# Filler matmuls on the tensor engine during the setup and first batch of a DiT block kernel

A Trainium2 kernel in raw Bass, reviewed for correctness before it was run.

## The reference

~~~python
import numpy as np
import jax
import jax.numpy as jnp
def _softmax(x, axis=-1):
    return jax.nn.softmax(x, axis=axis)
def _gelu(x):
    return jax.nn.gelu(x, approximate=True)
def _silu(x):
    return jax.nn.silu(x)
def _sigmoid(x):
    return jax.nn.sigmoid(x)
def _layernorm(x, axis=-1, eps=1e-05):
    m = jnp.mean(x, axis=axis, keepdims=True)
    v = jnp.var(x, axis=axis, keepdims=True)
    return (x - m) / jnp.sqrt(v + eps)
def _scatter_add(tgt, idx, src, axis=0):
    return tgt.at[idx].add(src)
def _segment_sum(src, seg, n):
    return jax.ops.segment_sum(src, seg, n)
kernel_name = 'mk_cond_seq_d1_seqx_r4_6c8ee7'
def setup_inputs(seed: int=0):
    np.random.seed(seed)
    _w = jnp.asarray
    def _rec_inputs():
        import jax
        import jax.numpy as jnp
        _rk = jax.random.key(seed)
        x = 1.648e-05 + 1 * jax.random.normal(jax.random.fold_in(_rk, 1), (32, 256, 288), jnp.float32)
        _lenS = 256 - jax.random.randint(jax.random.fold_in(_rk, 7), (32,), 0, max(1, 256 // 4) + 1, jnp.int32)
        _lenS2 = 256 - jax.random.randint(jax.random.fold_in(_rk, 8), (32,), 0, max(1, 256 // 4) + 1, jnp.int32)
        cond_1152 = 0.00914911 + 1.00357 * jax.random.normal(jax.random.fold_in(_rk, 11), (32, 288), jnp.float32)
        return (x, cond_1152)
    x, cond_1152 = _rec_inputs()
    def _L0_cond_setup():
        import jax, jax.numpy as jnp
        import numpy as np
        B, L, C = (8, 256, 288)
        H = 16
        D = C // H
        FF = int(C * 4.0)
        EPS = 1e-06
        def _layernorm(x):
            mu = jnp.mean(x, axis=-1, keepdims=True)
            var = jnp.mean(jnp.square(x - mu), axis=-1, keepdims=True)
            return (x - mu) * jax.lax.rsqrt(var + EPS)
        def _modulate(x, shift, scale):
            return x * (1.0 + scale) + shift
        def _attention(h, W_qkv, b_qkv, W_proj, b_proj):
            b, l, c = h.shape
            qkv = h @ W_qkv + b_qkv
            qkv = qkv.reshape(b, l, 3, H, D)
            q, k, v = (qkv[:, :, 0], qkv[:, :, 1], qkv[:, :, 2])
            scale = D ** (-0.5)
            scores = jnp.einsum('blhd,bmhd->bhlm', q * scale, k)
            attn = jax.nn.softmax(scores, axis=-1)
            o = jnp.einsum('bhlm,bmhd->blhd', attn, v).reshape(b, l, c)
            return o @ W_proj + b_proj
        key = jax.random.key(seed)
        ks = jax.random.split(key, 12)
        s = 0.02
        return {'x': jax.random.normal(ks[0], (B, L, C), jnp.float32), 'c': jax.random.normal(ks[1], (B, 1, C), jnp.float32), 'W_qkv': jax.random.normal(ks[2], (C, 3 * C), jnp.float32) * s, 'b_qkv': jnp.zeros((3 * C,), jnp.float32), 'W_proj': jax.random.normal(ks[3], (C, C), jnp.float32) * s, 'b_proj': jnp.zeros((C,), jnp.float32), 'W_fc1': jax.random.normal(ks[4], (C, FF), jnp.float32) * s, 'b_fc1': jnp.zeros((FF,), jnp.float32), 'W_fc2': jax.random.normal(ks[5], (FF, C), jnp.float32) * s, 'b_fc2': jnp.zeros((C,), jnp.float32), 'W_ada': jax.random.normal(ks[6], (C, 6 * C), jnp.float32) * s, 'b_ada': jnp.zeros((6 * C,), jnp.float32)}
    _L0_cond_all = _L0_cond_setup()
    _L0_cond_in = {k: v for k, v in _L0_cond_all.items() if k in ('W_qkv', 'b_qkv', 'W_proj', 'b_proj', 'W_fc1', 'b_fc1', 'W_fc2', 'b_fc2', 'W_ada', 'b_ada')}
    del _L0_cond_all
    return {'x': x, 'cond_1152': cond_1152, 'L0_cond_W_qkv': _L0_cond_in['W_qkv'], 'L0_cond_b_qkv': _L0_cond_in['b_qkv'], 'L0_cond_W_proj': _L0_cond_in['W_proj'], 'L0_cond_b_proj': _L0_cond_in['b_proj'], 'L0_cond_W_fc1': _L0_cond_in['W_fc1'], 'L0_cond_b_fc1': _L0_cond_in['b_fc1'], 'L0_cond_W_fc2': _L0_cond_in['W_fc2'], 'L0_cond_b_fc2': _L0_cond_in['b_fc2'], 'L0_cond_W_ada': _L0_cond_in['W_ada'], 'L0_cond_b_ada': _L0_cond_in['b_ada']}
def reference(x, cond_1152, L0_cond_W_qkv, L0_cond_b_qkv, L0_cond_W_proj, L0_cond_b_proj, L0_cond_W_fc1, L0_cond_b_fc1, L0_cond_W_fc2, L0_cond_b_fc2, L0_cond_W_ada, L0_cond_b_ada):
    import jax
    import jax.numpy as jnp
    def _L0_cond_ref(x, c, W_qkv, b_qkv, W_proj, b_proj, W_fc1, b_fc1, W_fc2, b_fc2, W_ada, b_ada):
        import jax, jax.numpy as jnp
        import numpy as np
        B, L, C = (8, 256, 288)
        H = 16
        D = C // H
        FF = int(C * 4.0)
        EPS = 1e-06
        def _layernorm(x):
            mu = jnp.mean(x, axis=-1, keepdims=True)
            var = jnp.mean(jnp.square(x - mu), axis=-1, keepdims=True)
            return (x - mu) * jax.lax.rsqrt(var + EPS)
        def _modulate(x, shift, scale):
            return x * (1.0 + scale) + shift
        def _attention(h, W_qkv, b_qkv, W_proj, b_proj):
            b, l, c = h.shape
            qkv = h @ W_qkv + b_qkv
            qkv = qkv.reshape(b, l, 3, H, D)
            q, k, v = (qkv[:, :, 0], qkv[:, :, 1], qkv[:, :, 2])
            scale = D ** (-0.5)
            scores = jnp.einsum('blhd,bmhd->bhlm', q * scale, k)
            attn = jax.nn.softmax(scores, axis=-1)
            o = jnp.einsum('bhlm,bmhd->blhd', attn, v).reshape(b, l, c)
            return o @ W_proj + b_proj
        ada = jax.nn.silu(c) @ W_ada + b_ada
        shift_msa, scale_msa, gate_msa, shift_mlp, scale_mlp, gate_mlp = jnp.split(ada, 6, axis=-1)
        h = _modulate(_layernorm(x), shift_msa, scale_msa)
        x = x + gate_msa * _attention(h, W_qkv, b_qkv, W_proj, b_proj)
        h = _modulate(_layernorm(x), shift_mlp, scale_mlp)
        mlp = jax.nn.gelu(h @ W_fc1 + b_fc1, approximate=True) @ W_fc2 + b_fc2
        x = x + gate_mlp * mlp
        return x
    x = _L0_cond_ref(x, cond_1152[:, None, :], L0_cond_W_qkv, L0_cond_b_qkv, L0_cond_W_proj, L0_cond_b_proj, L0_cond_W_fc1, L0_cond_b_fc1, L0_cond_W_fc2, L0_cond_b_fc2, L0_cond_W_ada, L0_cond_b_ada)
    return x
_drawn_inputs = setup_inputs
def setup_inputs(seed=0):
    import zlib
    import numpy as np
    out = dict(_drawn_inputs(seed))
    spreads = {'L0_cond_b_qkv': (0.0, 0.8),
     'L0_cond_b_proj': (0.0, 0.36),
     'L0_cond_b_fc1': (0.0, 0.8),
     'L0_cond_b_fc2': (0.0, 0.362),
     'L0_cond_b_ada': (0.0, 0.397)}
    factors = {'L0_cond_W_qkv': 8.0, 'L0_cond_W_proj': 5.523}
    for name, (base, spread) in spreads.items():
        noise = np.random.default_rng([zlib.crc32(name.encode()), seed]).standard_normal(out[name].shape)
        drawn = base * np.exp(spread * noise) if base else spread * noise
        out[name] = jnp.asarray(drawn.astype(out[name].dtype))
    for name, factor in factors.items():
        out[name] = (out[name] * factor).astype(out[name].dtype)
    return out
~~~

## The kernel before

This version passed the check below.

Parts that the change does not touch are left out, as marked.

~~~python
import math
from contextlib import ExitStack
import concourse.bass as bass
from concourse import mybir
from concourse.alu_op_type import AluOpType as ALU
F32 = mybir.dt.float32
F32R = mybir.dt.float32r
ACT = mybir.ActivationFunctionType
AX = mybir.AxisListType
B, L, C = 32, 256, 288
H = 16
D = C // H
FF = 4 * C
EPS = 1e-6
P = 128
NT = L // P
REM = C - 2 * P
KR = 3 * REM
CX = C + 2 * REM
KRB = KR + 2
PAIRS = H // 2
QUADS = H // 4
KS = 3 * D
KH = 2 * KS
KM = KH + 2
VB = 32
NF = FF // P
FU = (NF + 1) // 2
FC2_PARTS = 3
NV = 4
SCALE = float(D) ** -0.5
HALVES = 2
HP = PAIRS // HALVES
SLOTS = 3
QK = 2 * C
QK_TILES = (QK + P - 1) // P
QK_PARTS = (QK_TILES + 1) // 2
HALF_ROWS = QK // HALVES
GROUPS = 4
MXW = 64 + 4 * GROUPS
READS = 8
X_USES = 2 + QK_PARTS + NT
USE_QK, USE_V = 2, 2 + QK_PARTS
A_USES = 2 + NT + 2 + 3
USE_PROJ, USE_LT, USE_FC1 = 2, 2 + NT, 4 + NT
B_USES = 2 + NT
USE_FC2 = 2
TURN_USES = 2 * QUADS
PE_ORDER = [
# ... lines 50 to 57 left out
ACT_ORDER = [
# ... lines 59 to 64 left out
DVE_ORDER = [
# ... lines 66 to 73 left out
POOL_ORDER = [
# ... lines 75 to 78 left out
SYNC_ORDER = [
# ... lines 80 to 85 left out
]
def wait(eng, sem, value):
    if value > 0:
        eng.wait_ge(sem, value)
# ... lines 90 to 96 left out
def dit_block(nc, x, cond, w_qkv, b_qkv, w_proj, b_proj, w_fc1, b_fc1, w_fc2, b_fc2, w_ada, b_ada, out, gates_dram,
              qk_dram):
    with ExitStack() as ctx:
        def sb(name, shape, dt=F32):
            return ctx.enter_context(nc.sbuf_tensor(name, shape, dt))
        def sem(name):
            return ctx.enter_context(nc.semaphore(name))
        def sems(name, n):
            return [sem(f"{name}{i}") for i in range(n)]
        def bank(name, shape=(P, 512)):
            return ctx.enter_context(nc.psum_tensor(name, list(shape), F32))
        score_bank = [bank(f"score_bank{i}") for i in range(2)]
        st_bank = bank("st_bank", (P, 2, NT, L))
        turn_bank = bank("turn_bank")
        mt_ps = score_bank[1][:, 0:NT * P]
        x_bank = bank("x_bank")
        a_bank = bank("a_bank")
# ... lines 114 to 121 left out
        w2, w2_raw = sb_twice("w2", [P, 2, NF, C])
        ident = sb("ident", [P, P])
        minus_lo = sb("minus_lo", [P, 1])
        mhalf = sb("mhalf", [P, NT])
# ... lines 126 to 159 left out
        xl3 = sb("xl3", [P, 2, L], F32R)
        xr3 = sb("xr3", [P, L], F32R)
        gh, gh_raw = sb_twice("gh", [P, NF * L])
        gl, g = sb_twice("gl", [P, NF * L])
        consts = sem("consts")
        iota_step = sem("iota_step")
        w_hi = sem("w_hi")
        minus_step = sem("minus_step")
        w_split = sem("w_split")
        c_loaded = sem("c_loaded")
        ada_first = sem("ada_first")
        ada_rest = sem("ada_rest")
        b_fc2_loaded = sem("b_fc2_loaded")
        ada_exp = sem("ada_exp")
        silu_step = sem("silu_step")
        ada_turned = sem("ada_turned")
        ada_sT = sem("ada_sT")
        ada_mod = sem("ada_mod")
        ada_gate = sem("ada_gate")
        gates_ready = sem("gates_ready")
        mod_ready = sem("mod_ready")
        gates_stored = sem("gates_stored")
        x_loaded = sems("x_loaded", 2)
        ln1_dve = sem("ln1_dve")
        rstd1 = sem("rstd1")
        mod1_set = sem("mod1_set")
        x_full = sem("x_full")
        x_drained = sem("x_drained")
        x1_hi = sem("x1_hi")
        x1_lo = sem("x1_lo")
        x1_rem = sem("x1_rem")
        qk_hi = sem("qk_hi")
        qk_stored = sems("qk_stored", QK_TILES)
        qk_rows = sems("qk_rows", SLOTS)
        s_full = sems("s_full", 2)
        s_max = sems("s_max", 2)
        mt_full = sem("mt_full")
        mt_drained = sem("mt_drained")
        mx_rows = sems("mx_rows", 2)
        st_full = sem("st_full")
        e_ready = sem("e_ready")
        turn_full = sem("turn_full")
        turn_drained = sem("turn_drained")
        recip = sem("recip")
        o_ready = sem("o_ready")
        o_hi = sem("o_hi")
        gate_loaded = sems("gate_loaded", 2)
        res_loaded = sems("res_loaded", 2)
        a_full = sem("a_full")
        a_drained = sem("a_drained")
        b_full = sem("b_full")
        b_drained = sem("b_drained")
        proj_added = sem("proj_added")
        fc2_added = sem("fc2_added")
        ln2_dve = sem("ln2_dve")
        biased = sem("biased")
        rstd2 = sem("rstd2")
        mod2_set = sem("mod2_set")
        x3_hi = sem("x3_hi")
        x3_lo = sem("x3_lo")
        x3_rem = sem("x3_rem")
        g_hi = sem("g_hi")
        g_lo = sem("g_lo")
        stored = sems("stored", 2)
        passed = sem("passed")
        loads, at = [], 0
        for w, bias, dst, raw, n in ((w_qkv, b_qkv, wq, wq_raw, 3 * C), (w_proj, b_proj, wp, wp_raw, C),
                                     (w_fc1, b_fc1, w1, w1_raw, FF)):
            for k in range(2):
                loads.append(("full", w, None, raw[:, 2 + k, :], dst[:, k, :], dst[:, 2 + k, :], n, k))
            loads.append(("rem", w, bias, g[0:KRB, at:at + n], dst[0:KRB, 4, :], None, n, 2))
            at += n
        for f in range(0, NF, 3):
            raw, hi, lo = (v.rearrange("p f c -> p (f c)")
                           for v in (w2_raw[:, 1, f:f + 3, :], w2[:, 0, f:f + 3, :], w2[:, 1, f:f + 3, :]))
            loads.append(("fc2", w_fc2, None, raw, hi, lo, 3 * C, f))
        N_FIRST = 3
        w_loaded = sems("w_loaded", len(loads))
        K_ROWS = [(0, P), (P, P), (2 * P, REM)]
        e_flat = e[:, :, :, :, :].rearrange("p a b c d -> p (a b c d)")
        w_ada_sb = [e_flat[:, 0:6 * C], e_flat[:, 6 * C:12 * C], gh_raw[0:REM + 1, 0:6 * C]]
        ADA_FIRST = 2 * C
        c_in, c_exp = x1[0:B, 0, 0, :], x1[0:B, 0, 1, :]
        c_sig, c_silu = tmp[0:B, 0, :], tmp[0:B, 1, :]
        sT = onat[:, 0, 0:3 * B].rearrange("p (k b) -> p k b", k=3)
        MOD_OF = [0, 1, 3, 4]
        gate_of = {2: a_bank, 5: b_bank}
        mod_of = {0: turn_bank[:, 0:2 * 3 * B],
                  1: st_bank[:, 0, :, :].rearrange("p u l -> p (u l)")[:, 0:2 * 3 * B]}
        mod_of = {n: ps.rearrange("p (v c b) -> p v c b", v=2, c=3) for n, ps in mod_of.items()}
        gate_val = gate[0:B, 1, :, :]
        b_fc2_row = e_flat[0:B, 12 * C:13 * C]
        MX_SET, KL_SET, QL_SET, VE_SET = 1, 2, [3, 5, 6], 4
        def products(xh, xl, xr, w):
            return [(xh[:, 0, :], w[:, 0, :]), (xh[:, 1, :], w[:, 1, :]), (xh[:, 0, :], w[:, 2, :]),
                    (xh[:, 1, :], w[:, 3, :]), (xl[:, 0, :], w[:, 0, :]), (xl[:, 1, :], w[:, 1, :]),
                    (xr[0:KRB, :], w[0:KRB, 4, :])]
        def qk_tiles(n):
            tiles = range(2 * n, min(2 * n + 2, QK_TILES))
            rows = min(P, QK - 2 * n * P)
            return tiles, rows, x_bank[0:rows, 0:len(tiles) * L].rearrange("p (c l) -> p c l", l=L)
        def half_use(b, half):
            u = b * HALVES + half
            return u % SLOTS, u // SLOTS
        def fc1_use(b, n):
            if n % 2:
                return b_bank, b_full, b_drained, B_USES * b + n // 2
            return a_bank, a_full, a_drained, A_USES * b + USE_FC1 + n // 2
        block = ctx.enter_context(nc.Block())
        @block.sync
        def _(sp):
            sp.dma_start(c_in, cond).then_inc(c_loaded, 16)
            def load_ada(cols, done):
                for k, (r0, nr) in enumerate(K_ROWS):
                    sp.dma_start(w_ada_sb[k][0:nr, cols], w_ada[r0:r0 + nr, cols]).then_inc(done, 16)
            load_ada(slice(0, ADA_FIRST), ada_first)
            sp.dma_start(w_ada_sb[2][REM:REM + 1, :], b_ada.rearrange("(a c) -> a c", a=1)).then_inc(ada_first, 16)
            def load_weights(i):
                kind, w, bias, to, _hi, _lo, n, k = loads[i]
                if kind == "full":
                    sp.dma_start(to, w[k * P:(k + 1) * P, :]).then_inc(w_loaded[i], 16)
                elif kind == "rem":
                    for r in range(3):
                        sp.dma_start(to[REM * r:REM * (r + 1), :], w[2 * P:C, :]).then_inc(w_loaded[i], 16)
                    for r in range(2):
                        sp.dma_start(to[KR + r:KR + r + 1, :], bias.rearrange("(a n) -> a n", a=1)
                                     ).then_inc(w_loaded[i], 16)
                else:
                    sp.dma_start(to.rearrange("p (f c) -> p f c", f=3),
                                 w[k * P:(k + 3) * P, :].rearrange("(f p) c -> p f c", p=P)).then_inc(w_loaded[i], 16)
            def fetch_x(b):
                wait(sp, ln1_dve, 4 * b - 4)
                sp.dma_start(xin[:, b % 2], x[b].rearrange("(p t) c -> p t c", t=NT)).then_inc(x_loaded[b % 2], 16)
            def ln1_stats(b, _):
                if b >= 2:
                    fetch_x(b)
            def res(b, _):
                if b == 0:
                    sp.wait_ge(gates_ready, 3)
                    sp.dma_start(gates_dram, gate_val).then_inc(gates_stored, 16)
                    sp.wait_ge(gates_stored, 16)
                wait(sp, stored[b % 2], 16 * (b // 2))
                sp.dma_start(x1[:, b % 2], x[b].rearrange("(p t) c -> p t c", t=NT)).then_inc(res_loaded[b % 2], 16)
                sp.dma_start(gate[:, b % 2], gates_dram[b].unsqueeze(0).broadcast_to([P, 3, C])
                             ).then_inc(gate_loaded[b % 2], 16)
            def qkw(b, c):
                sp.wait_ge(x_drained, X_USES * b + USE_QK + c // 2 + 1)
                if c == 0 and b >= 2:
                    for half in range(HALVES):
                        slot, use = half_use(b - 2, half)
                        sp.wait_ge(qk_rows[slot], 16 * 3 * 4 * (use + 1))
                rows = min(P, QK - c * P)
                sp.dma_start(qk_dram[b % 2, :, c * P:c * P + rows, :].rearrange("s c l -> c s l"),
                             qst[0:rows, c, :, :].bitcast(F32)).then_inc(qk_stored[c], 16)
            def qkr(b, n):
                half, w, i, r = n // 12, n // 6 % 2, n // 3 % 2, n % 3
                slot, use = half_use(b, half)
                if n % 12 == 0:
                    for c in range(0, 3) if half == 0 else range(2, QK_TILES):
                        sp.wait_ge(qk_stored[c], 16 * (b + 1))
                    if use == 0:
                        sp.wait_ge(consts, QL_SET[slot])
                    else:
                        before = b * HALVES + half - SLOTS
                        sp.wait_ge(st_full, PAIRS * (before // HALVES) + HP * (before % HALVES + 1))
                part = ((0, 0, 1), (0, 1, 0))[w][r]
                c0 = half * HALF_ROWS + (w * 2 + i) * D * HP
                rows = slice(KS * i + D * r, KS * i + D * (r + 1))
                to = ql[rows, slot, i, :, :] if w == 0 else kl[rows, slot, :, :]
                sp.dma_start(to.rearrange("p j l -> p (j l)").bitcast(F32),
                             qk_dram[b % 2, part, c0:c0 + D * HP, :].rearrange("(d j) l -> d (j l)", j=HP)
                             ).then_inc(qk_rows[slot], 16)
            def mx_out(b, gr):
                sp.wait_ge(mt_drained, GROUPS * b + gr + 1)
                slot, _use = half_use(b, gr // 2)
                j0 = 2 * (gr % 2)
                for i in range(2):
                    sp.dma_start(ql[KH + i:KH + i + 1, slot, i, j0:j0 + 2, :].bitcast(F32),
                                 mxs[64 + 2 * i:66 + 2 * i, gr % 2, :].bitcast(F32)).then_inc(mx_rows[gr % 2], 16)
            def store(b, _):
                sp.wait_ge(fc2_added, NT * (b + 1))
                sp.dma_start(out[b].rearrange("(p t) c -> p t c", t=NT), x1[:, b % 2]).then_inc(stored[b % 2], 16)
            fetch_x(0)
            for i in range(N_FIRST):
                load_weights(i)
            load_ada(slice(ADA_FIRST, 6 * C), ada_rest)
            fetch_x(1)
            sp.dma_start(b_fc2_row, b_fc2.rearrange("(a c) -> a c", a=1).broadcast_to([B, C])).then_inc(b_fc2_loaded, 16)
            for i in range(N_FIRST, len(loads)):
                load_weights(i)
            run(SYNC_ORDER, {"ln1_stats": ln1_stats, "res": res, "qkw": qkw, "qkr": qkr, "mx": mx_out, "store": store})
            for i in range(2):
                sp.wait_ge(stored[i], 16 * (B // 2))
        @block.tensor
        def _(pe):
            pe.wait_ge(iota_step, 2)
            pe.wait_ge(silu_step, 3)
            for k, (r0, nr) in enumerate(K_ROWS):
                last = nc.tensor.transpose(b_bank[0:nr, k * B:(k + 1) * B], c_silu[:, r0:r0 + nr], ident[0:B, 0:B])
            last.then_inc(ada_turned, 1)
            pe.wait_ge(ada_sT, 1)
            def mod_columns(n):
                for i in range(2):
                    c0 = MOD_OF[2 * n + i] * C
                    for c in range(3):
                        for k, (_r, nr) in enumerate(K_ROWS):
                            rows = nr + (k == 2)
                            for r in range(1 if c < 2 else 3):
                                to = mod_of[n][:, i, c, :] if c < 2 else mod_of[n][REM * r:REM * (r + 1), i, c, :]
                                cols = slice(c0 + c * P, min(c0 + (c + 1) * P, c0 + C))
                                last = nc.tensor.matmul(to, w_ada_sb[k][0:rows, cols], sT[0:rows, k, :],
                                                        start=(k == 0), stop=(k == 2))
                last.then_inc(ada_mod, 1)
            def gate_rows(v, k):
                rows = K_ROWS[k][1] + (k == 2)
                last = nc.tensor.matmul(gate_of[v][0:B, 0:C], sT[0:rows, k, :], w_ada_sb[k][0:rows, v * C:(v + 1) * C],
                                        start=(k == 0), stop=(k == 2))
                if k == 2:
                    last.then_inc(ada_gate, 1)
            pe.wait_ge(ada_first, 16 * 4)
            mod_columns(0)
            def turn_x(bank, xn_, n):
                for t in range(NT):
                    if n == 0:
                        for c in range(2):
                            last = nc.tensor.transpose(bank[:, c * L + t * P:c * L + (t + 1) * P],
                                                       xn_[:, t, c * P:(c + 1) * P], ident[:, :])
                    else:
                        last = nc.tensor.transpose(bank[0:KR, t * P:(t + 1) * P], xn_[:, t, 2 * P:CX],
                                                   ident[:, :])
                return last
            def xt(b, n):
                pe.wait_ge(ln1_dve, 4 * b + 4)
                wait(pe, x_drained, X_USES * b + n)
                turn_x(x_bank, xn, n).then_inc(x_full, 1)
            def qk(b, n):
                if b == 0:
                    pe.wait_ge(w_split, 3)
                pe.wait_ge(x1_lo, b + 1)
                pe.wait_ge(x1_rem, b + 1)
                pe.wait_ge(x_drained, X_USES * b + USE_QK + n)
                tiles, _rows, _ps = qk_tiles(n)
                for k, c in enumerate(tiles):
                    pr = products(xh1, xl1, xr1, wq)
                    for i, (xa, wa) in enumerate(pr):
                        last = nc.tensor.matmul(x_bank[:, k * L:(k + 1) * L], wa[:, c * P:(c + 1) * P], xa,
                                                start=(i == 0), stop=(i == len(pr) - 1))
                last.then_inc(x_full, 1)
                if b == 0 and n == 0:
                    pe.wait_ge(ada_rest, 16 * 3)
                    mod_columns(1)
                elif b == 0:
                    gate_rows(2, n - 1)
            def v(b, t):
                pe.wait_ge(x_drained, X_USES * b + USE_V + t)
                pr = products(xh1, xl1, xr1, wq)
                for i, (xa, wa) in enumerate(pr):
                    last = nc.tensor.matmul(x_bank[:, 0:C], xa[:, t * P:(t + 1) * P], wa[:, QK:QK + C],
                                            start=(i == 0), stop=(i == len(pr) - 1))
                last.then_inc(x_full, 1)
                if b == 0 and t == 0:
                    gate_rows(2, 2)
                elif b == 0:
                    for k in range(3):
                        gate_rows(5, k)
            def s(b, j):
                slot, use = half_use(b, j // HP)
                if j % HP == 0:
                    pe.wait_ge(qk_rows[slot], 16 * 3 * 4 * (use + 1))
                if b == 0 and j == 0:
                    pe.wait_ge(consts, VE_SET)
                for i in range(2):
                    wait(pe, s_max[i], PAIRS * b + j)
                    if i == 1 and j % 2 == 0:
                        wait(pe, mt_drained, GROUPS * b + j // 2)
                    for t in range(NT):
                        last = nc.tensor.matmul(score_bank[i][:, t * L:(t + 1) * L],
                                                ql[0:KH, slot, i, j % HP, t * P:(t + 1) * P], kl[0:KH, slot, j % HP, :],
                                                start=True, stop=True)
                    last.then_inc(s_full[i], 1)
            def mt(b, gr):
                for i in range(2):
                    pe.wait_ge(s_max[i], PAIRS * b + 2 * gr + 2)
                for t in range(NT):
                    last = nc.tensor.transpose(mt_ps[0:68, t * P:(t + 1) * P],
                                               mx[:, b % 2, t, 4 * gr:4 * gr + 68], ident[:, :])
                last.then_inc(mt_full, 1)
            def st(b, j):
                slot, _use = half_use(b, j // HP)
                gr = j // 2
                if j % 2 == 0:
                    pe.wait_ge(mx_rows[gr % 2], 32 * (2 * b + gr // 2 + 1))
                if b == 0 and j == 0:
                    pe.wait_ge(gates_ready, 3)
                    pe.wait_ge(mod_ready, 2)
                wait(pe, e_ready, PAIRS * b + j)
                for i in range(2):
                    for u in range(NT):
                        last = nc.tensor.matmul(st_bank[:, i, u, :], kl[0:KM, slot, j % HP, u * P:(u + 1) * P],
                                                ql[0:KM, slot, i, j % HP, :], start=True, stop=True)
                last.then_inc(st_full, 1)
            def pv(b, q):
                pe.wait_ge(e_ready, PAIRS * b + 2 * q + 2)
                if q == 0:
                    pe.wait_ge(x_drained, X_USES * (b + 1))
                wait(pe, turn_drained, TURN_USES * b + 2 * q)
                for u in range(NT):
                    for c in range(4):
                        last = nc.tensor.matmul(turn_bank[VB * c:VB * (c + 1), 0:L], ve[:, b % 2, u, 4 * q + c, :],
                                                e[:, 2 * (q % 2) + c // 2, c % 2, u, :],
                                                start=(u == 0), stop=(u == NT - 1))
                last.then_inc(turn_full, 1)
            def on(b, q):
                pe.wait_ge(turn_drained, TURN_USES * b + 2 * q + 1)
                for t in range(NT):
                    last = nc.tensor.transpose(turn_bank[:, t * P:(t + 1) * P], ots[:, t * P:(t + 1) * P], ident[:, :])
                last.then_inc(turn_full, 1)
            def ot(b, n):
                pe.wait_ge(o_ready, b + 1)
                wait(pe, a_drained, A_USES * b + n)
                turn_x(a_bank, onat, n).then_inc(a_full, 1)
            def proj(b, t):
                if b == 0:
                    pe.wait_ge(w_split, 6)
                pe.wait_ge(a_drained, A_USES * b + USE_PROJ + t)
                pr = products(xh3, xl3, xr3, wp)
                for i, (xa, wa) in enumerate(pr):
                    last = nc.tensor.matmul(a_bank[:, 0:C], xa[:, t * P:(t + 1) * P], wa,
                                            start=(i == 0), stop=(i == len(pr) - 1))
                last.then_inc(a_full, 1)
            def lt(b, n):
                pe.wait_ge(ln2_dve, 4 * b + 4)
                pe.wait_ge(a_drained, A_USES * b + USE_LT + n)
                turn_x(a_bank, xn2, n).then_inc(a_full, 1)
            def fc1(b, n):
                if b == 0:
                    pe.wait_ge(w_split, 9)
                pe.wait_ge(x3_lo, b + 1)
                pe.wait_ge(x3_rem, b + 1)
                bank, full, drained, use = fc1_use(b, n)
                wait(pe, drained, use)
                for f in range(2 * n, min(2 * n + 2, NF)):
                    pr = products(xh3, xl3, xr3, w1)
                    for i, (xa, wa) in enumerate(pr):
                        last = nc.tensor.matmul(bank[:, (f % 2) * L:(f % 2 + 1) * L], wa[:, f * P:(f + 1) * P], xa,
                                                start=(i == 0), stop=(i == len(pr) - 1))
                last.then_inc(full, 1)
            def fc2(b, n):
                t, part = n // FC2_PARTS, n % FC2_PARTS
                if part == 0:
                    if b == 0:
                        pe.wait_ge(w_split, len(loads))
                    pe.wait_ge(b_drained, B_USES * b + USE_FC2 + t)
                last_f = (part + 1) * NF // FC2_PARTS - 1
                pe.wait_ge(g_lo, FU * b + last_f // 2 + 1)
                for f in range(part * NF // FC2_PARTS, last_f + 1):
                    cols = slice(f * L + t * P, f * L + (t + 1) * P)
                    nc.tensor.matmul(b_bank[:, 0:C], gh[:, cols], w2[:, 0, f, :], start=(f == 0), stop=False)
                    nc.tensor.matmul(b_bank[:, 0:C], gh[:, cols], w2[:, 1, f, :], start=False, stop=False)
                    last = nc.tensor.matmul(b_bank[:, 0:C], gl[:, cols], w2[:, 0, f, :], start=False,
                                            stop=(f == NF - 1))
                if part == FC2_PARTS - 1:
                    last.then_inc(b_full, 1)
            run(PE_ORDER, {"xt": xt, "qk": qk, "v": v, "s": s, "mt": mt, "st": st, "pv": pv, "on": on, "ot": ot,
                           "proj": proj, "lt": lt, "fc1": fc1, "fc2": fc2})
        @block.scalar
        def _(act):
            act.wait_ge(c_loaded, 16)
            nc.scalar.activation(c_exp, c_in, ACT.Exp, scale=-1.0).then_inc(ada_exp, 1)
            def round_weights(i):
                kind, _w, _bias, raw, hi, _lo, _n, _k = loads[i]
                act.wait_ge(w_loaded[i], 80 if kind == "rem" else 16)
                nc.scalar.copy(hi, raw).then_inc(w_hi, 1)
            for i in range(2):
                round_weights(i)
            def xt(b, n):
                act.wait_ge(mod1_set, b + 1)
                if n == 0:
                    wait(act, x1_lo, b)
                    wait(act, x1_rem, b)
                act.wait_ge(x_full, X_USES * b + n + 1)
                for c in (0, 1) if n == 0 else (2,):
                    rows = P if c < 2 else KR
                    last = nc.scalar.activation(v1[0:rows, c, :], x_bank[0:rows, (c % 2) * L:(c % 2 + 1) * L],
                                                ACT.Identity, bias=mod1[0:rows, c:c + 1], scale=mod1[0:rows, 3 + c:4 + c])
                last.then_inc(x_drained, 1)
                if b == 0 and n == 1:
                    round_weights(2)
            def qk(b, n):
                tiles, rows, ps = qk_tiles(n)
                for c in tiles:
                    wait(act, qk_stored[c], 16 * b)
                act.wait_ge(x_full, X_USES * b + USE_QK + n + 1)
                nc.scalar.copy(qst[0:rows, tiles[0]:tiles[-1] + 1, 0, :], ps).then_inc(qk_hi, 1)
            def v(b, t):
                act.wait_ge(x_full, X_USES * b + USE_V + t + 1)
                nc.scalar.copy(ve[:, b % 2, t, :, 0:D], x_bank[:, 0:C].rearrange("p (h d) -> p h d", h=H)
                               ).then_inc(x_drained, 1)
            def mt(b, gr):
                wait(act, mx_rows[gr % 2], 32 * (2 * b + gr // 2))
                act.wait_ge(mt_full, GROUPS * b + gr + 1)
                nc.scalar.copy(mxs[64:68, gr % 2, :], mt_ps[64:68, :]).then_inc(mt_drained, 1)
            def st(b, j):
                if j % 2 == 0:
                    wait(act, turn_full, TURN_USES * b + 2 * (j // 2 - 2) + 1)
                act.wait_ge(st_full, PAIRS * b + j + 1)
                nc.scalar.activation(e[:, j % 4, :, :, :].rearrange("p i u l -> p (i u l)"),
                                     st_bank[:, :, :, :].rearrange("p i u l -> p (i u l)"),
                                     ACT.Exp, scale=SCALE).then_inc(e_ready, 1)
                if b == 0:
                    for i in range(N_FIRST + j, N_FIRST + j + 1 if j < PAIRS - 1 else len(loads)):
                        round_weights(i)
            def pv(b, q):
                act.wait_ge(turn_full, TURN_USES * b + 2 * q + 1)
                nc.scalar.copy(ots[:, :], turn_bank[:, 0:L]).then_inc(turn_drained, 1)
            def ot(b, n):
                act.wait_ge(a_full, A_USES * b + n + 1)
                if n == 0:
                    nc.scalar.copy(xh3[:, :, :].rearrange("p c l -> p (c l)"), a_bank[:, :]).then_inc(o_hi, 1)
                else:
                    nc.scalar.copy(xr3[0:KR, :], a_bank[0:KR, 0:L]).then_inc(o_hi, 1)
            def lt(b, n):
                act.wait_ge(mod2_set, b + 1)
                if n == 0:
                    wait(act, x3_lo, b)
                    wait(act, x3_rem, b)
                act.wait_ge(a_full, A_USES * b + USE_LT + n + 1)
                for c in (0, 1) if n == 0 else (2,):
                    rows = P if c < 2 else KR
                    last = nc.scalar.activation(v3[0:rows, c, :], a_bank[0:rows, (c % 2) * L:(c % 2 + 1) * L],
                                                ACT.Identity, bias=mod2[0:rows, c:c + 1], scale=mod2[0:rows, 3 + c:4 + c])
                last.then_inc(a_drained, 1)
            def fc1(b, n):
                if b == 0 and n == 0:
                    act.wait_ge(w_split, len(loads))
                bank, full, drained, use = fc1_use(b, n)
                act.wait_ge(full, use + 1)
                cols = min(2 * L, NF * L - 2 * L * n)
                nc.scalar.activation(g[:, 2 * L * n:2 * L * n + cols], bank[:, 0:cols], ACT.Gelu_apprx_tanh
                                     ).then_inc(drained, 1)
            run(ACT_ORDER, {"xt": xt, "qk": qk, "v": v, "mt": mt, "st": st, "pv": pv, "ot": ot, "lt": lt, "fc1": fc1})
        @block.vector
        def _(dve):
            nc.vector.memset(mod[:, :, :], 0.0)
            nc.vector.memset(minus_lo[:, :], 0.0).then_inc(minus_step, 1)
            dve.wait_ge(minus_step, 1)
            nc.vector.memset(minus_lo[REM:2 * REM, 0:1], -1.0)
            nc.vector.memset(minus_lo[KR:P, 0:1], -1.0).then_inc(minus_step, 1)
            dve.wait_ge(minus_step, 2)
            nc.vector.memset(minus_lo[KR:KR + 1, 0:1], 0.0)
            nc.vector.memset(mhalf[:, :], -0.5)
            nc.vector.memset(xr1[KR:KRB, :].bitcast(F32), 1.0)
            nc.vector.memset(xr3[KR:KRB, :].bitcast(F32), 1.0)
            dve.wait_ge(c_loaded, 16)
            dve.wait_ge(ada_exp, 1)
            nc.vector.tensor_scalar(c_exp, c_exp, 1.0, None, ALU.add).then_inc(silu_step, 1)
            dve.wait_ge(silu_step, 1)
            nc.vector.reciprocal(c_sig, c_exp).then_inc(silu_step, 1)
            dve.wait_ge(silu_step, 2)
            nc.vector.tensor_tensor(c_silu, c_in, c_sig, ALU.mult).then_inc(silu_step, 1)
            dve.wait_ge(ada_turned, 1)
            nc.vector.tensor_copy(sT[:, 0:2, :], b_bank[:, 0:2 * B].rearrange("p (k b) -> p k b", k=2))
            nc.vector.memset(sT[REM:REM + 1, 2, :], 1.0)
# ... lines 623 to 697 left out
            def qk(b, n):
# ... lines 699 to 701 left out
                nc.vector.tensor_tensor(qst[0:rows, tt, 1, :], ps, qst[0:rows, tt, 0, :].bitcast(F32), ALU.subtract
                                        ).then_inc(x_drained, 1)
                if b == 0 and n == QK_PARTS - 1:
                    modulation(1)
            def head_max(b, h):
                if b == 0 and h == 0:
                    gates()
                j, i = h // 2, h % 2
                col = 64 + 4 * (j // 2) + 2 * i + j % 2
                dve.wait_ge(s_full[i], PAIRS * b + j + 1)
                nc.vector.tensor_reduce(mx[:, b % 2, :, col:col + 1],
                                        score_bank[i][:, :].rearrange("p (t l) -> p t l", t=NT),
                                        AX.X, ALU.max).then_inc(s_max[i], 1)
            def on(b, q):
                dve.wait_ge(turn_full, TURN_USES * b + 2 * q + 2)
# ... lines 717 to 741 left out
            def proj(b, t):
                if t == 0:
                    dve.wait_ge(gate_loaded[b % 2], 16 * (b // 2 + 1))
                wait(dve, proj_added, NT * (b - 1) + t + 1)
                dve.wait_ge(a_full, A_USES * b + USE_PROJ + t + 1)
                nc.vector.tensor_tensor(tmp[:, t, :], a_bank[:, 0:C], gate[:, b % 2, 0, :], ALU.mult
# ... lines 748 to 764 left out
            def sum2(b, t):
                wait(dve, fc2_added, NT * (b - 1) + t + 1)
                dve.wait_ge(b_full, B_USES * b + USE_FC2 + t + 1)
                nc.vector.tensor_tensor(tmp2[:, t, :], b_bank[:, 0:C], gate[:, b % 2, 1, :], ALU.mult
# ... lines 769 to 773 left out
        def _(pool):
            nc.gpsimd.memset(ident[:, :], 0.0).then_inc(iota_step, 1)
            pool.wait_ge(iota_step, 1)
            nc.gpsimd.affine_select(out=ident[:, :], in_=ident[:, :], compare_op=ALU.not_equal, fill=1.0, base=0,
                                    pattern=[[-1, P]], channel_multiplier=1).then_inc(iota_step, 1)
            nc.gpsimd.memset(mx[:, :, :, :], 0.0).then_inc(consts, 1)
# ... lines 780 to 787 left out
            def ln1_vectors(b):
                wait(pool, x_drained, X_USES * (b - 1) + 2)
                nc.gpsimd.tensor_copy(mod1[:, :], mod[:, 0:6, b:b + 1]).then_inc(mod1_set, 1)
            def ln1(b, _):
# ... lines 792 to 794 left out
            def ln2(b, _):
                wait(pool, a_drained, A_USES * (b - 1) + USE_LT + 2)
                if b == 0:
                    pool.wait_ge(mod_ready, 2)
# ... lines 799 to 840 left out
NAMES = ["x", "cond_1152", "L0_cond_W_qkv", "L0_cond_b_qkv", "L0_cond_W_proj", "L0_cond_b_proj", "L0_cond_W_fc1",
# ... lines 842 to 846 left out
def kernel(**inputs):
# ... lines 848 to 852 left out
    for name in NAMES:
# ... lines 854 to 858 left out
        args.append(nc.dram_tensor(f"in_{name}", a.shape, mybir.dt.from_np(a.dtype), kind="ExternalInput").ap())
    args.append(nc.dram_tensor("out_0", (B, L, C), F32, kind="ExternalOutput").ap())
    args.append(nc.dram_tensor("gates", (B, 3, C), F32, kind="Internal").ap())
    args.append(nc.dram_tensor("qk_rows", (2, 2, QK, L), F32, kind="Internal").ap())
# ... lines 863 to 866 left out
~~~

## The change

The change keeps the PE array active while it would otherwise wait in the prologue and in the first batch, so that its clock does not fall back to the slow state. A helper `keep_busy(n)` issues n identity-by-identity matmuls into `score_bank[1][:, 0:P]`, a bank whose contents are not needed at those moments. It is called around the conditioning matmuls, after the first batch's input transposes, and before each score pair of batch 0 after the first. At the score pairs, a wait on `s_max[1]` precedes the filler so that the previous scores have been reduced.

~~~diff
--- before.py
+++ after.py
@@ -351,9 +351,13 @@
             for i in range(2):
                 sp.wait_ge(stored[i], 16 * (B // 2))
         @block.tensor
         def _(pe):
+            def keep_busy(n):
+                for _ in range(n):
+                    nc.tensor.matmul(score_bank[1][:, 0:P], ident[:, :], ident[:, :], start=True, stop=True)
             pe.wait_ge(iota_step, 2)
+            keep_busy(9)
             pe.wait_ge(silu_step, 3)
             for k, (r0, nr) in enumerate(K_ROWS):
                 last = nc.tensor.transpose(b_bank[0:nr, k * B:(k + 1) * B], c_silu[:, r0:r0 + nr], ident[0:B, 0:B])
             last.then_inc(ada_turned, 1)
@@ -375,10 +379,12 @@
                 last = nc.tensor.matmul(gate_of[v][0:B, 0:C], sT[0:rows, k, :], w_ada_sb[k][0:rows, v * C:(v + 1) * C],
                                         start=(k == 0), stop=(k == 2))
                 if k == 2:
                     last.then_inc(ada_gate, 1)
+            keep_busy(1)
             pe.wait_ge(ada_first, 16 * 4)
             mod_columns(0)
+            keep_busy(3)
             def turn_x(bank, xn_, n):
                 for t in range(NT):
                     if n == 0:
                         for c in range(2):
@@ -391,8 +397,10 @@
             def xt(b, n):
                 pe.wait_ge(ln1_dve, 4 * b + 4)
                 wait(pe, x_drained, X_USES * b + n)
                 turn_x(x_bank, xn, n).then_inc(x_full, 1)
+                if b == 0:
+                    keep_busy((2, 14)[n])
             def qk(b, n):
                 if b == 0:
                     pe.wait_ge(w_split, 3)
                 pe.wait_ge(x1_lo, b + 1)
@@ -423,8 +431,11 @@
                     for k in range(3):
                         gate_rows(5, k)
             def s(b, j):
                 slot, use = half_use(b, j // HP)
+                if b == 0 and j > 0:
+                    wait(pe, s_max[1], PAIRS * b + j)
+                    keep_busy(2)
                 if j % HP == 0:
                     pe.wait_ge(qk_rows[slot], 16 * 3 * 4 * (use + 1))
                 if b == 0 and j == 0:
                     pe.wait_ge(consts, VE_SET)
~~~

## The check

The check is the build for the chip, then a run in the instruction-level simulator with its race detector on. The run must end, and the outputs must be finite and agree with the reference within bounds. The ways it can end:

A. it passes
B. a data race: two accesses to the same memory (SBUF, PSUM or DRAM) that nothing orders, a PSUM bank conflict among them
C. a semaphore race: a wait that different increments can meet, or an increment or clear that is not ordered with a wait and can change what the wait sees
D. deadlock or hang: instructions wait on each other for ever, whether the build finds the cycle, the simulator stops, or the run times out
E. NaN or inf turns up in an output or on the way
F. wrong values: finite, but they differ from the reference by more than the check allows
G. a read of memory that was never written or still holds another tile's data, or an access out of bounds
H. the build refuses the kernel: no space, an operand or instruction that the hardware rules do not allow, or a check of the builder such as low-precision accumulation
I. the chip stops the program with an error

## The review, before the run

**What is new.** The PE gains writes to `score_bank[1][:, 0:P]`, plus one wait. That bank has two lives. It holds the scores of head i=1, which DVE reads in `head_max`. Through `mt_ps = score_bank[1][:, 0:NT * P]` it also holds the transposed maxima, which ACT reads in `mt`. Every filler must be ordered against both readers.

**Prologue fillers: safe.**
- `keep_busy(9)` follows `pe.wait_ge(iota_step, 2)`, so `ident` is complete.
- `keep_busy(1)`, `keep_busy(3)` and the `(2, 14)[n]` after `xt(0, n)` all precede `s(0, 0)`, since the scores need `qk(0, *)` and that needs `xt`. Nobody reads the bank yet.
- `mod_columns(0)`, the `c_silu` transposes and `x_bank` use other banks. The `then_inc` calls sit on the real instructions, so no count moves.
- Shapes: ident is fp32 128x128 and the output is 128 fp32 columns in one bank. Each filler is its own `start=True, stop=True` group, and no other group is open in that bank.

**Score fillers against DVE: safe.** `wait(pe, s_max[1], PAIRS * b + j)` means `head_max` has read pair j-1 of bank 1. The same wait already stood before the i=1 matmuls. Moving it ahead of the i=0 matmuls adds no cycle, because that `head_max` needs only `s_full[1] >= j`, which was issued earlier. DVE alone increments `s_max[1]`.

**Score fillers against ACT: the doubtful place.**
- `mt(0, gr)` waits for `s_max[i] >= 2*gr + 2`, so it must follow `s(0, 2*gr + 1)` on the PE.
- `s(0, 2*gr + 2)` waits for `mt_drained >= gr + 1`, so `mt(0, gr)` must precede it.
- Hence, whatever `PE_ORDER` holds, `mt(0,0)`, `mt(0,1)` and `mt(0,2)` lie before `s(0,2)`, `s(0,4)` and `s(0,6)`.

At `s(0,2)` the filler waits only for `s_max[1] >= 2`. `mt(0,0)` already required that, so the wait passes at once. Two matmuls then overwrite columns 0:128 of the bank that the transposes have just filled.

ACT's read, `nc.scalar.copy(mxs[64:68, gr % 2, :], mt_ps[64:68, :])`, starts only after `mt_full`. Its completion is signalled by `mt_drained`. The old guard, `if i == 1 and j % 2 == 0: wait(pe, mt_drained, GROUPS * b + j // 2)`, comes after the fillers inside the i loop, so it protects the real scores only.

The ACT read and the PE write touch the same bank and quadrant with no semaphore between them. The Trainium skill's PSUM page says that engines meeting in one bank and quadrant must be guarded by semaphore, because the hardware raises an error and does not arbitrate. Even without a collision in time, ACT may copy identity rows in place of the t=0 maxima.

**Could the hidden order close it?** It could if a PE step between `mt(0, gr)` and `s(0, 2*gr + 2)` waited on something after ACT's copy. `st(0, 2*gr)` would do so through `mx_rows`. However, the double-buffered `mxs` and the `mx_rows` pair suggest that the next scores are issued while the maxima travel through DMA. The `mt_drained` wait, placed after the i=0 matmuls, also reads as one that really blocks. All three even pairs would need such cover.

**Other items.** Odd j is safe: `s(0, j-1)` already waited for `mt_drained`, and no `mt` lies between. Batches after 0 issue no fillers. The real score matmuls use `start=True`, so filler values do not leak into sums. If the maxima are lost, softmax is shift invariant, so values might survive, but the unordered pair remains.

Least trusted: `keep_busy(2)` in `s` for even j, directly after `mt`.

Chances: A 13, B 80, C 1, D 1, E 1, F 2, G 1, H 1, I 0.

Forecast: B

## The result

The version failed with a data race.

~~~text
PsumBankConflict: PSUM bank conflict (core 0): Activation READ(score_bank1) and the earlier PE WRITE(score_bank1) both use PSUM bank 1, partitions 64-95, and nothing orders them: the earlier instruction is PE instruction #187 and engine Activation is only synchronized with PE instructions through #185. Two engines may not access one 2048-byte PSUM bank within the same 32-partition quadrant at the same time, reads included and whether or not their bytes overlap (here partitions 0-127 on PE and 64-67 on Activation): the bank is one single-ported RAM per partition and the hardware does not arbitrate. On trn2 the NEFF runs to completion and NRT reports TRAINIUM_NC_ERROR_TYPE_PSUM_COLLISION (NRT_EXEC_COMPLETED_WITH_ERR, code 1004), a colliding read can return corrupted data and a colliding Activation or DVE write is mostly dropped; measured for every pairing of a PE write, an Activation read or write and a DVE read or write in one block, clean across quadrants and across banks. Order the two with a semaphore wait, or put them on different banks. (neuron-cc's scheduler fences such pairs, in a pass concourse does not run; Tile serializes the accesses to each PSUM bank.)
Prior Instruction I-2329 :  PE Matmult out=[dt.float32@score_bank1_set:[[512, 128], [1, 128]]] in=[dt.float32@ident_set:[[128, 128], [1, 128]], dt.float32@ident_set:[[128, 128], [1, 128]]] start_tensor_calc=True stop_tensor_calc=True tile_size=(128, 128) tile_position=(0, 0) 
Current Instruction I-15494 : ACT TensorCopy wait:S[mt_full]>=1 out=[dt.float32r@mxs_set+32768:[[512, 4], [1, 256]]] in=[dt.float32@score_bank1_set+32768:[[512, 4], [1, 256]]]  update:S[mt_drained]++1
~~~

## The repair

A later version passed the same check. Against the failing version:

~~~diff
--- before.py
+++ after.py
@@ -428,18 +428,19 @@
                 if b == 0 and t == 0:
                     gate_rows(2, 2)
                 elif b == 0:
                     for k in range(3):
                         gate_rows(5, k)
             def s(b, j):
                 slot, use = half_use(b, j // HP)
                 if b == 0 and j > 0:
                     wait(pe, s_max[1], PAIRS * b + j)
+                    wait(pe, mt_drained, GROUPS * b + j // 2)
                     keep_busy(2)
                 if j % HP == 0:
                     pe.wait_ge(qk_rows[slot], 16 * 3 * 4 * (use + 1))
                 if b == 0 and j == 0:
                     pe.wait_ge(consts, VE_SET)
                 for i in range(2):
                     wait(pe, s_max[i], PAIRS * b + j)
                     if i == 1 and j % 2 == 0:
                         wait(pe, mt_drained, GROUPS * b + j // 2)
~~~

## Why

**The fault.** The new block at the top of `s` guards the filler against only one of the bank's two readers:

`wait(pe, s_max[1], PAIRS * b + j)`
`keep_busy(2)`

`s_max[1]` says that DVE has reduced the earlier scores. `score_bank[1]` also carries `mt_ps = score_bank[1][:, 0:NT * P]`, the transposed maxima, which ACT copies out. The end of that copy is signalled by `mt_drained`. The existing wait on it, under `if i == 1 and j % 2 == 0`, comes after the filler, so in that step it protects only the real i=1 score matmuls.

**The trip.** The message shows ACT's copy with `wait:S[mt_full]>=1`. Its code waits for `GROUPS * b + gr + 1`, so this is `mt(0, 0)`.

On the PE, `mt(0, 0)` waits for `s_max[i] >= 2`, so it comes after `s(0, 1)`. The i=1 half of `s(0, 2)` waits for `mt_drained >= 1`, so `mt(0, 0)` must come before it. Any filler from `s(0, 3)` on follows that wait and is ordered behind the copy. The unordered filler is therefore one of the two in `s(0, 2)`.

Its own wait, `s_max[1] >= 2`, was already required by `mt(0, 0)` and holds nothing back. The prior instruction in the message agrees: ident by ident, 128 columns, into `score_bank1`.

**The numbers.** ACT learns of the PE's progress through `mt_full`, which the second transpose of `mt(0, 0)` raises. If that transpose is #185, only one PE instruction lies between it and the write #187. A full `st`, with its four matmuls, would not fit there, so `s(0, 2)` follows `mt(0, 0)` with no covering step.

**The repair.** It adds one line before `keep_busy(2)`:

`wait(pe, mt_drained, GROUPS * b + j // 2)`

Here b is 0. The value is 0 at j=1, and `wait` skips it. It is 1 at j=2 and 3, 2 at j=4 and 5, and 3 at j=6 and 7.

ACT raises `mt_drained` on the copy itself, so at even j the fillers start only after the copy of the preceding group. At odd j the value is already met or skipped. This is a real order between the two engines, so it cures the race and does not merely quiet the checker.

It makes no cycle in the steps shown: `s(0, j)` needed the same value before its i=1 matmuls anyway, and the first copy waits only on `mt_full`. The repaired version passed. The price in batch 0 is that the fillers and the i=0 scores of each even pair after the first now wait for ACT's copy too.

No other line changed. All the other fillers stayed and passed: the prologue ones and those in `xt`.

**Not settled.** The run stopped at the first conflict, so j=4 and j=6 were not tested: their fillers lack the same wait in the code, but whether another PE step, such as an `st`, orders them behind the copy depends on `PE_ORDER`, which is left out. Whether #186 is the first filler or a wait instruction is not shown. Whether the outputs would have left the allowed bounds is not run, and neither is the effect on time.

## On a chip

Yes, it can do harm: the Trainium skill's PSUM page says that a PE write meeting an ACT read in one bank and quadrant raises a collision error, completes with status 1004 and can give the reader wrong data. If the two miss each other in time but the filler lands first, the code shows ACT copying rows of the identity in place of the t=0 maxima; whether that would move the outputs out of bounds is not run.

## The review in hindsight

The review was right in letter and in place. The deciding step was to list both lives of `score_bank[1]`, as scores read by DVE and as `mt_ps` read by ACT. It then asked which semaphore closes each one, and found that the `mt_drained` guard comes "after the fillers inside the i loop".

It also fixed the position of `mt(0, gr)` between two score steps from the waits alone, although `PE_ORDER` was left out. The remaining doubt, whether some step in between covered the copy, was stated as a doubt and priced.

One small reason was loose. For odd j it said that `s(0, j-1)` "already waited for mt_drained". At j=1 that wait has value 0 and is skipped. The filler there is safe for another reason: `mt(0, 0)` cannot run before `s(0, 1)`, so no maxima are in the bank yet.

## What to carry to other kernels

When a change writes into a buffer as scratch, list every alias of it and every reader of each alias, and find the semaphore that ends each read. Here `score_bank[1]` had two names, two readers and two semaphores, and only one was awaited before the filler. When new work goes in front of old work on the same bank, look at every wait that protected the old work, including one tucked inside a later loop and condition, and put the new work behind each that ends another engine's use of the bank, after checking that the earlier wait closes no cycle. On PSUM, between two engines, a different column range is no defence, because the conflict is by bank and 32-partition quadrant.
